# Segment cut for the two-block state scan moved from the decay tiles into the step-size buffer, with decay and copy scheduling adjusted

A Trainium2 kernel in raw Bass, reviewed for correctness before it was run.

## The reference

~~~python
import numpy as np
import jax
import jax.numpy as jnp
def _softmax(x, axis=-1):
    return jax.nn.softmax(x, axis=axis)
def _gelu(x):
    return jax.nn.gelu(x, approximate=True)
def _silu(x):
    return jax.nn.silu(x)
def _sigmoid(x):
    return jax.nn.sigmoid(x)
def _layernorm(x, axis=-1, eps=1e-05):
    m = jnp.mean(x, axis=axis, keepdims=True)
    v = jnp.var(x, axis=axis, keepdims=True)
    return (x - m) / jnp.sqrt(v + eps)
def _scatter_add(tgt, idx, src, axis=0):
    return tgt.at[idx].add(src)
def _segment_sum(src, seg, n):
    return jax.ops.segment_sum(src, seg, n)
kernel_name = 'mk_recurrent_d1_jaxref_r4_5c5fb3'
def setup_inputs(seed: int=0):
    np.random.seed(seed)
    _w = jnp.asarray
    def _L0_attn_setup():
        import jax, jax.numpy as jnp
        import numpy as np
        D_INNER, D_STATE, DT_RANK = (256, 16, 32)
        def _selective_scan(x, x_proj_w, dt_proj_w, dt_proj_b, A_log, Dp):
            A = -jnp.exp(A_log)
            dbc = jnp.einsum('bld,nd->bln', x, x_proj_w)
            delta, Bm, Cm = jnp.split(dbc, [DT_RANK, DT_RANK + D_STATE], axis=-1)
            delta = jax.nn.softplus(jnp.einsum('blr,dr->bld', delta, dt_proj_w) + dt_proj_b)
            deltaA = jnp.exp(delta[..., None] * A)
            BX = delta[..., None] * Bm[:, :, None, :] * x[..., None]
            def comb(e1, e2):
                a1, b1 = e1
                a2, b2 = e2
                return (a2 * a1, a2 * b1 + b2)
            _, hs = jax.lax.associative_scan(comb, (deltaA, BX), axis=1)
            y = jnp.einsum('blds,bls->bld', hs, Cm)
            return y + Dp * x
        key = jax.random.key(seed)
        ks = jax.random.split(key, 12)
        B, L = (4, 512)
        A_row = jnp.log(jnp.arange(1, D_STATE + 1, dtype=jnp.float32))
        A_log = jnp.tile(A_row[None, :], (D_INNER, 1))
        s = 0.02
        return {'x': jax.random.normal(ks[0], (B, L, D_INNER), jnp.float32), 'x_proj_w': jax.random.normal(ks[1], (DT_RANK + 2 * D_STATE, D_INNER), jnp.float32) * s, 'dt_proj_w': jax.random.normal(ks[2], (D_INNER, DT_RANK), jnp.float32) * DT_RANK ** (-0.5), 'dt_proj_b': jax.random.normal(ks[3], (D_INNER,), jnp.float32) * 0.1 - 4.0, 'A_log': A_log, 'D': jnp.ones((D_INNER,), jnp.float32), 'x_proj_b_w': jax.random.normal(ks[4], (DT_RANK + 2 * D_STATE, D_INNER), jnp.float32) * s, 'dt_proj_b_w': jax.random.normal(ks[5], (D_INNER, DT_RANK), jnp.float32) * DT_RANK ** (-0.5), 'dt_proj_b_b': jax.random.normal(ks[6], (D_INNER,), jnp.float32) * 0.1 - 4.0, 'A_b_log': A_log, 'D_b': jnp.ones((D_INNER,), jnp.float32)}
    _L0_attn_in = _L0_attn_setup()
    def _L0_ffn_setup():
        import jax, jax.numpy as jnp
        import numpy as np
        B, S, H = (8, 1024, 256)
        NAV = 128
        E = 8
        F = 2 * H
        key = jax.random.key(seed)
        ks = jax.random.split(key, 12)
        def w(k, shape, fan_in):
            return jax.random.normal(k, shape, dtype=jnp.float32) / np.sqrt(fan_in)
        return {'hidden_states': jax.random.normal(ks[0], (B, S, H), dtype=jnp.float32), 'Wp1': w(ks[1], (H, NAV), H), 'bp1': jnp.zeros((NAV,), jnp.float32), 'Wp2': w(ks[2], (NAV, E), NAV), 'bp2': jnp.zeros((E,), jnp.float32), 'W1': w(ks[3], (E, H, F), H), 'b1': jnp.zeros((E, F), jnp.float32), 'W2': w(ks[4], (E, F, H), F), 'b2': jnp.zeros((E, H), jnp.float32), 'Wo': w(ks[5], (H, H), H), 'bo': jnp.zeros((H,), jnp.float32)}
    _L0_ffn_in = _L0_ffn_setup()
    _d = {'L0_attn_x': _L0_attn_in['x'], 'L0_attn_x_proj_w': _L0_attn_in['x_proj_w'], 'L0_attn_dt_proj_w': _L0_attn_in['dt_proj_w'], 'L0_attn_dt_proj_b': _L0_attn_in['dt_proj_b'], 'L0_attn_A_log': _L0_attn_in['A_log'], 'L0_attn_D': _L0_attn_in['D'], 'L0_attn_x_proj_b_w': _L0_attn_in['x_proj_b_w'], 'L0_attn_dt_proj_b_w': _L0_attn_in['dt_proj_b_w'], 'L0_attn_dt_proj_b_b': _L0_attn_in['dt_proj_b_b'], 'L0_attn_A_b_log': _L0_attn_in['A_b_log'], 'L0_attn_D_b': _L0_attn_in['D_b'], 'L0_ffn_Wp1': _L0_ffn_in['Wp1'], 'L0_ffn_bp1': _L0_ffn_in['bp1'], 'L0_ffn_Wp2': _L0_ffn_in['Wp2'], 'L0_ffn_bp2': _L0_ffn_in['bp2'], 'L0_ffn_W1': _L0_ffn_in['W1'], 'L0_ffn_b1': _L0_ffn_in['b1'], 'L0_ffn_W2': _L0_ffn_in['W2'], 'L0_ffn_b2': _L0_ffn_in['b2'], 'L0_ffn_Wo': _L0_ffn_in['Wo'], 'L0_ffn_bo': _L0_ffn_in['bo']}
    _x0 = _d['L0_attn_x']
    _d['L0_attn_x'] = jax.random.normal(jax.random.fold_in(jax.random.key(seed), 1), (32, 512, 256), dtype=_x0.dtype)
    del _x0
    return _d
def reference(L0_attn_x, L0_attn_x_proj_w, L0_attn_dt_proj_w, L0_attn_dt_proj_b, L0_attn_A_log, L0_attn_D, L0_attn_x_proj_b_w, L0_attn_dt_proj_b_w, L0_attn_dt_proj_b_b, L0_attn_A_b_log, L0_attn_D_b, L0_ffn_Wp1, L0_ffn_bp1, L0_ffn_Wp2, L0_ffn_bp2, L0_ffn_W1, L0_ffn_b1, L0_ffn_W2, L0_ffn_b2, L0_ffn_Wo, L0_ffn_bo):
    def _L0_attn_ref(x, x_proj_w, dt_proj_w, dt_proj_b, A_log, D, x_proj_b_w, dt_proj_b_w, dt_proj_b_b, A_b_log, D_b):
        import jax, jax.numpy as jnp
        import numpy as np
        D_INNER, D_STATE, DT_RANK = (256, 16, 32)
        def _selective_scan(x, x_proj_w, dt_proj_w, dt_proj_b, A_log, Dp):
            A = -jnp.exp(A_log)
            dbc = jnp.einsum('bld,nd->bln', x, x_proj_w)
            delta, Bm, Cm = jnp.split(dbc, [DT_RANK, DT_RANK + D_STATE], axis=-1)
            delta = jax.nn.softplus(jnp.einsum('blr,dr->bld', delta, dt_proj_w) + dt_proj_b)
            deltaA = jnp.exp(delta[..., None] * A)
            BX = delta[..., None] * Bm[:, :, None, :] * x[..., None]
            def comb(e1, e2):
                a1, b1 = e1
                a2, b2 = e2
                return (a2 * a1, a2 * b1 + b2)
            _, hs = jax.lax.associative_scan(comb, (deltaA, BX), axis=1)
            y = jnp.einsum('blds,bls->bld', hs, Cm)
            return y + Dp * x
        y = _selective_scan(x, x_proj_w, dt_proj_w, dt_proj_b, A_log, D)
        xb = x[:, ::-1]
        yb = _selective_scan(xb, x_proj_b_w, dt_proj_b_w, dt_proj_b_b, A_b_log, D_b)
        return y + yb[:, ::-1]
    def _L0_ffn_ref(hidden_states, Wp1, bp1, Wp2, bp2, W1, b1, W2, b2, Wo, bo):
        import jax, jax.numpy as jnp
        import numpy as np
        B, S, H = (8, 1024, 256)
        NAV = 128
        E = 8
        F = 2 * H
        last = hidden_states[:, -1, :]
        logits = jax.nn.gelu(last @ Wp1 + bp1, approximate=False) @ Wp2 + bp2
        action_probs = jax.nn.softmax(logits, axis=-1)
        sel = jnp.argmax(action_probs, axis=-1)
        w1 = W1[sel]
        w2 = W2[sel]
        h = jax.nn.gelu(jnp.einsum('bsh,bhf->bsf', hidden_states, w1) + b1[sel][:, None, :], approximate=False)
        reasoned = jnp.einsum('bsf,bfh->bsh', h, w2) + b2[sel][:, None, :]
        out = reasoned @ Wo + bo
        return hidden_states + 0.3 * out
    x = L0_attn_x
    xn = _layernorm(x, axis=-1)
    s = _L0_attn_ref(xn, L0_attn_x_proj_w, L0_attn_dt_proj_w, L0_attn_dt_proj_b, L0_attn_A_log, L0_attn_D, L0_attn_x_proj_b_w, L0_attn_dt_proj_b_w, L0_attn_dt_proj_b_b, L0_attn_A_b_log, L0_attn_D_b)
    g = _silu(_L0_ffn_ref(xn, L0_ffn_Wp1, L0_ffn_bp1, L0_ffn_Wp2, L0_ffn_bp2, L0_ffn_W1, L0_ffn_b1, L0_ffn_W2, L0_ffn_b2, L0_ffn_Wo, L0_ffn_bo))
    x = x + s * g
    return x
_drawn_inputs = setup_inputs
def setup_inputs(seed=0):
    import zlib
    import numpy as np
    out = dict(_drawn_inputs(seed))
    spreads = {'L0_attn_D': (1.0, 0.2),
     'L0_attn_D_b': (1.0, 0.2),
     'L0_ffn_bp1': (0.0, 0.1),
     'L0_ffn_bp2': (0.0, 0.1),
     'L0_ffn_b1': (0.0, 0.774),
     'L0_ffn_b2': (0.0, 0.505),
     'L0_ffn_bo': (0.0, 0.496)}
    factors = {'L0_attn_x_proj_w': 8.0,
     'L0_attn_dt_proj_w': 8.0,
     'L0_attn_dt_proj_b': 8.0,
     'L0_attn_A_log': 8.0,
     'L0_attn_x_proj_b_w': 8.0,
     'L0_attn_dt_proj_b_w': 8.0,
     'L0_attn_dt_proj_b_b': 8.0,
     'L0_attn_A_b_log': 8.0}
    for name, (base, spread) in spreads.items():
        noise = np.random.default_rng([zlib.crc32(name.encode()), seed]).standard_normal(out[name].shape)
        drawn = base * np.exp(spread * noise) if base else spread * noise
        out[name] = jnp.asarray(drawn.astype(out[name].dtype))
    for name, factor in factors.items():
        out[name] = (out[name] * factor).astype(out[name].dtype)
    return out
~~~

## The kernel before

This version passed the check below.

Parts that the change does not touch are left out, as marked.

~~~python
import concourse.bass as bass
from concourse import mybir
from contextlib import ExitStack
def mamba_moe_block(nc, x, xw_f, dtw_f, dtb_f, alog_f, d_f, xw_b, dtw_b, dtb_b, alog_b, d_b,
                    wp1, bp1, wp2, bp2, w1, b1, w2, b2, wo, bo,
                    w2o_dram, bias_dram, b_dram, out):
    f32, bf16, u32 = mybir.dt.float32, mybir.dt.bfloat16, mybir.dt.uint32
    f32r = mybir.dt.float32r
    ALU, ACT = mybir.AluOpType, mybir.ActivationFunctionType
    NB, T, D = x.shape
    P = 128
    DT = D // P
    C = T // P
    N = alog_f.shape[1]
    R = dtw_f.shape[1]
    NE, _, F = w1.shape
    FT = F // P
    STEPS = 2 * N
    UNITS = 13
    RING = 4
    DSLOTS = 2
    HSLOTS = 4
    BRING, CRING, C_AHEAD = 6, 5, 3
    TSLOTS, XSLOTS = 3, 3
    MEAN, SCALE, SHIFT, NORM = 0, 1, 6, 6
    TRANS, XNT, PROJECT, HIGH, LOW = (6, 7), (8, 9), (8, 9), 11, 12
    B_TURN, B_COPY = 11, 13
    EXPAND, ABS = (14, 15, 24, 25), (16, 17, 26, 27)
    EXP, LN, SQUARE, RATIO = (18, 27), (19, 28), (20, 29), (21, 30)
    LOG1P, STEPSIZE, DX = (25, 36), (27, 39), (28, 43)
    DX_TURN, DX_COPY = (28, 29, 44, 45), (30, 31, 46, 47)
    FFN_IN, HIDDEN, GELU = (16, 16, 18, 18, 20, 20, 22, 22), (18, 20, 22, 24), 31
    FFN_OUT, GATE = (31, 31, 32, 32, 34, 34, 35, 35), (35, 38)
    FFN_OUT_FIRST, GATE_FIRST = (33, 33, 34, 34, 36, 36, 37, 37), (36, 38)
    Y_OUT, Y_RESIDUAL = 1, 3
    SKIP = {0: ((0, 0), (2, 0)), 1: ((0, 1), (1, 0), (1, 1), (2, 1)), 4: ((3, 0), (3, 1))}
    TURNED, SCALED_AT, TURN_LEAD = (5, 6, 8, 9, 11, 13, 14, 15, 22, 24, 26, 28, 30), (1, 2, 3, 4, 5, 7, 9, 10, 17, 19, 21, 23, 25), 3
    POOL_B = [s for s in range(STEPS) if s not in TURNED]
    POOL_C, C_LAG, ADD_LAG = (2, 4, 5, 7, 9, 10, 11, 12, 16, 18, 20, 22, 26, 27), 4, 2
    ON_DVE = [s for s in range(STEPS) if s not in POOL_C]
    NT, NBX, ND, NPC = len(TURNED), len(POOL_B), len(ON_DVE), len(POOL_C)
    ADDED = [s for i in range(STEPS + ADD_LAG) for s in ((i - ADD_LAG,) if i - ADD_LAG in POOL_C else ()) + ((i,) if i in ON_DVE else ())]
    FIRST_TURNED = [next(i for i, s in enumerate(TURNED) if s >= g * N) for g in range(2)]
    EDGED_SB = [s for s in TURNED if TURNED.index(s) - FIRST_TURNED[s // N] < TSLOTS]
    EDGED = [s for s in POOL_B if s % N < DSLOTS or s - DSLOTS in TURNED]
    AHEAD = {14: 22, 15: 24, 16: 26, 23: 28}
    EPS = 1e-5
    LN_SCALE, LN_SHIFT = 0.6110144853591919, 0.6499999761581421
    SQ_SCALE, SQ_SHIFT = 0.19103506207466125, -1.1882922649383545
    RATIO_SCALE, RATIO_SHIFT = -0.547777533531189, -0.11567272990942001
    ctx = ExitStack()
    with ctx:
        def sb(name, shape, dt=f32):
            return ctx.enter_context(nc.sbuf_tensor(name, shape, dt))
        def pb2(name, shape):
            return ctx.enter_context(nc.psum_tensor(name, shape, f32))
        def sem(name):
            return ctx.enter_context(nc.semaphore(name))
        ident = sb("ident", [P, P])
        selector = sb("selector", [P, 2 * N], f32r)
        ones_row = sb("ones_row", [1, P])
        eps = sb("eps", [P, 1])
        ln_shift = sb("ln_shift", [P, 1])
        sq_shift = sb("sq_shift", [P, 1])
# ... lines 65 to 69 left out
        alog = sb("alog", [P, 2, DT, N])
        rate = sb("rate", [P, 2, DT, N])
        dskip = sb("dskip", [P, 2, DT])
        dsum = sb("dsum", [P, DT])
# ... lines 74 to 120 left out
        dxb = sb("dxb", [P, XSLOTS, C, D])
        decay_sb = sb("decay_sb", [P, TSLOTS, DT, T])
        w1_sb = sb("w1_sb", [P, DT, F])
        w2o_sb = sb("w2o_sb", [P, FT, D])
# ... lines 125 to 134 left out
        og = sb("og", [P, C, D])
        xw_raw, xl, xnl, wp1_sb = (decay_sb[:, 0, 0, 0:D], decay_sb[0:NB, 0, 0, D:2 * D], decay_sb[0:NB, 0, 1, 0:D],
                                   decay_sb[:, 0, 1, D:2 * D].rearrange("p (k m) -> p k m", k=DT))
        dtw_raw = decay_sb[:, 1, 0, :].rearrange("p (g k m) -> p g k m", g=2, k=DT)
        wo_sb = decay_sb[:, 1, 1, :].rearrange("p (k n) -> p k n", k=DT)
        bo_row, bias_rest, bias_rest2 = dxb[0:1, 0, 0, :], dxb[0:NE, 0, 1, :], dxb[0:NE, 0, 2, :]
        w2_in = (w2o_sb, xres)
        w2T_sb = hc[:, 0, :, :]
        w2T = w2T_sb.rearrange("p a (j k f) -> p (a j) k f", k=DT, f=P)
        w2o_st = (og, zz)
        dps = [pb2("decay0", [P, DT, T]), pb2("decay1", [P, DT, T])]
        cps = pb2("c", [P, T])
        yps = pb2("y", [P, C, D])
        fps = pb2("front", [P, T])
        y_bank = [yps[:, 2 * h:2 * h + 2, :].rearrange("p c d -> p (c d)") for h in range(2)]
        w2T_ps, w2o_ps = y_bank, [[dps[a][:, h, :] for h in range(2)] for a in range(2)]
        router_ps, wx_ps, dtw_ps, bias_ps = cps, cps, fps, cps
        s_wload, s_rload = sem("weights_loaded"), sem("router_loaded")
        s_ident0, s_ident, s_const, s_sel = (sem(n) for n in ("ident0", "ident_ready", "const_ready", "sel_ready"))
        s_xwT, s_dtwT, s_wev, s_aexp, s_rate = (sem(n) for n in ("xw_turned", "dtw_turned", "projections_copied", "a_exp", "rate_ready"))
        s_rv, s_ra, s_rp = sem("router_dve"), sem("router_act"), sem("router_pe")
        s_sel_row = sem("expert_row_ready")
# ... lines 157 to 160 left out
        s_pf, s_hid = sem("front_unit_ready"), sem("hidden_copied")
        s_hi, s_lo = sem("high_done"), sem("low_done")
        s_abs, s_relu, s_ex, s_sq, s_lg = (sem(n) for n in ("abs_done", "relu_done", "ex_done", "square_done", "lg_done"))
        s_log1p, s_delta, s_dx = (sem(n) for n in ("log1p_done", "delta_done", "dx_done"))
        s_gelu, s_zz, s_gate = (sem(n) for n in ("gelu_done", "zz_done", "gate_done"))
        s_dbc, s_ratio = sem("dbc_moved"), sem("ratio_done")
        s_sqr = sem("newton_operands")
        s_nwt, s_xnwt = sem("newton_steps"), sem("router_newton_steps")
        s_wo, s_dsum = sem("wo_loaded"), sem("skip_weights_summed")
        s_w2, s_w2st = (sem("w2_loaded0"), sem("w2_loaded1")), (sem("w2o_stored0"), sem("w2o_stored1"))
        s_w2T, s_w2Tc, s_w2o, s_w2oc = (sem(n) for n in ("w2T_ready", "w2T_copied", "w2o_ready", "w2o_copied"))
        s_bias, s_biasc, s_biasst, s_b2T, s_dtz = (sem(n) for n in ("bias_ready", "bias_parts", "bias_stored", "b2T_loaded", "dtw_zeroed"))
        s_proj, s_bstored = sem("projected_copied"), sem("b_stored")
        s_bsb, s_bx = [sem(f"b_loaded{i}") for i in range(BRING)], sem("bx_done")
        s_decay, s_scan, s_cps, s_hc, s_red = (sem(n) for n in ("decay_done", "scan_done", "c_psum", "hc_done", "sum_states_done"))
        s_edge, s_diag = sem("segment_edges"), sem("skip_diagonal")
        s_edge_sb, s_decay_sb = sem("segment_edges_turned"), sem("decay_turned_done")
        s_csb, s_hcp = [sem(f"c_loaded{i}") for i in range(CRING)], sem("hc_pool_done")
        s_bturn, s_btok = sem("b_turned"), sem("b_tokens_copied")
        s_dxturn, s_dxT = sem("dx_turned"), sem("dx_tokens_copied")
        s_dxb, s_bxT = sem("dx_scaled"), sem("bx_turned")
        s_passed = sem("wait_passed")
        s_yg, s_out, s_store = sem("yg_done"), sem("out_done"), sem("stored")
        def wait(eng, s, value):
            if not isinstance(value, int) or value > 0:
                eng.wait_ge(s, value)
        def wait_alone(eng, s, value):
            if not isinstance(value, int) or value > 0:
                eng.wait_ge(s, value)
                eng.sem_inc(s_passed, 1)
        def on_dve(s):
            return sum(1 for v in ON_DVE if v < s)
        def on_pool(s):
            return sum(1 for v in POOL_C if v < s)
        def on_turn(s):
            return sum(1 for v in TURNED if v < s)
        def on_bx(s):
            return sum(1 for v in POOL_B if v < s)
        def added_through(row, s):
            if s < 0:
                row, s = row - 1, s + STEPS
            return row * STEPS + ADDED.index(s) + 1
        def rows(body):
            def run(eng):
                for row in range(NB):
                    body(row, row % 2, row == NB - 1)
            return run
        x_rows = x.rearrange("b (c p) d -> b p c d", p=P)
        out_rows = out.rearrange("b (c p) d -> b p c d", p=P)
# ... lines 210 to 213 left out
        def one(view, row):
            return view[row] if isinstance(row, int) else view[bass.ds(row, 1)].squeeze(0)
        block = ctx.enter_context(nc.Block())
        @block.sync
        def _(sp):
# ... lines 219 to 322 left out
            load_w2o(0, expert_of(0))
            def body(row, par, last):
                first, second_last = isinstance(row, int) and row == 0, isinstance(row, int) and row == NB - 2
                for s in range(STEPS):
                    if s in POOL_B:
                        j = on_bx(s) + BRING - 1
                        if j < NBX:
                            load_b(row, par, j)
                        elif not last:
                            load_b(row + 1, 1 - par, j - NBX)
                    if s - C_LAG in POOL_C:
                        i = on_pool(s - C_LAG) + C_AHEAD
                        if i < NPC:
                            load_c(row, par, i)
                        elif not last:
                            load_c(row + 1, 1 - par, i - NPC)
                    if s == 10:
                        if not first:
                            store(row - 1)
                        load_residual(row)
                        if not last:
                            load_expert(row + 1)
                    if s == 14 and not last:
                        if not second_last:
                            load_x(row + 2)
                        move_bc(row + 1, 1 - par)
            rows(body)(sp)
            store(NB - 1)
            sp.wait_ge(s_store, 16 * NB)
        @block.gpsimd
        def _(pool):
            nc.gpsimd.memset(dtw_raw[:, :, :, :], 0.0).then_inc(s_dtz, 1)
            nc.gpsimd.memset(ident[:, :], 0.0).then_inc(s_ident0, 1)
            nc.gpsimd.memset(ones_row[:, :], 1.0).then_inc(s_const, 1)
            nc.gpsimd.memset(eps[:, :], EPS).then_inc(s_const, 1)
            nc.gpsimd.memset(half_eps[:, :], -0.5 * EPS).then_inc(s_const, 1)
            nc.gpsimd.memset(sq_shift[:, :], SQ_SHIFT).then_inc(s_const, 1)
            nc.gpsimd.memset(ratio_shift[:, :], RATIO_SHIFT).then_inc(s_const, 1)
            nc.gpsimd.memset(ln_shift[:, :], LN_SHIFT).then_inc(s_const, 1)
            nc.gpsimd.memset(ones3[:, :], 1.0).then_inc(s_const, 1)
            pool.wait_ge(s_ident0, 1)
            nc.gpsimd.affine_select(out=ident[:, :], in_=ident[:, :], compare_op=ALU.not_equal, fill=1.0, base=0,
                                    pattern=[[-1, P]], channel_multiplier=1).then_inc(s_ident, 1)
            def step_x(row, par, g):
                pool.wait_ge(s_delta, row * 2 + g + 1)
                pool.wait_ge(s_xnT, row * 2 + 2)
                wait(pool, s_dxturn, (row - 1) * 2 * DT + g * DT + DT)
                nc.gpsimd.tensor_tensor(dx[:, g, :, :], delta[:, g * (1 + par), :, :], xnT[:, par, :, :], ALU.mult).then_inc(s_dx, 1)
            def log1p(row, g):
                pool.wait_ge(s_ratio, row * 2 + g + 1)
                nc.gpsimd.tensor_tensor(lg[:, :, :], lg[:, :, :], ex[:, g, :, :], ALU.mult).then_inc(s_log1p, 1)
            def step_size(row, par, g):
                pool.wait_ge(s_log1p, row * 2 + g + 1)
                pool.wait_ge(s_relu, row * 4 + 2 * g + 2)
                nc.gpsimd.tensor_tensor(delta[:, g * (1 + par), :, :], lg[:, :, :], delta[:, g * (1 + par), :, :], ALU.add).then_inc(s_delta, 1)
            def times_c(row, s):
                pool.wait_ge(s_scan, row * STEPS + s + 1)
                i = row * NPC + on_pool(s)
                pool.wait_ge(s_csb[i % CRING], i // CRING * 16 + 16)
                wait(pool, s_red, added_through(row, s - RING))
                nc.gpsimd.tensor_tensor(hc[:, s % RING, :, :], hs[:, s % HSLOTS, :, :],
                                        c_sb[:, i % CRING, :].unsqueeze(1).broadcast_to([P, DT, T]), ALU.mult).then_inc(s_hcp, 1)
            def times_b(row, s):
                g, i = s // N, row * NBX + on_bx(s)
                pool.wait_ge(s_bsb[i % BRING], i // BRING * 16 + 16)
                if s % N == 0:
                    pool.wait_ge(s_dx, row * 2 + g + 1)
                used = i - RING
                wait(pool, s_scan, used // NBX * STEPS + POOL_B[used % NBX] + 1)
                nc.gpsimd.tensor_tensor(bx[:, i % RING, :, :], dx[:, g, :, :],
                                        b_sb[:, i % BRING, :].unsqueeze(1).broadcast_to([P, DT, T]),
                                        ALU.mult).then_inc(s_bx, 1)
            def residual(row):
                pool.wait_ge(s_yg, row + 1)
                pool.wait_ge(s_xr, row * 16 + 16)
                nc.gpsimd.tensor_tensor(og[:, :, :], og[:, :, :], xres[:, :, :], ALU.add).then_inc(s_out, 1)
            def shift_of(row):
                wait_alone(pool, s_sqr, row * 3 + 3)
                wait(pool, s_xn, row * C)
                G = nc.gpsimd
                G.tensor_tensor(nwt[:, :], rsq[:, :], nvar[:, :], ALU.mult).then_inc(s_nwt, 1)
                wait_alone(pool, s_nwt, row * 3 + 1)
                G.tensor_scalar(nwt[:, :], nwt[:, :], 1.5, None, ALU.add).then_inc(s_nwt, 1)
                pool.wait_ge(s_nwt, row * 3 + 2)
                G.tensor_tensor(rs[:, :], nwt[:, :], rs[:, :], ALU.mult).then_inc(s_nwt, 1)
                pool.wait_ge(s_nwt, row * 3 + 3)
                G.tensor_tensor(shift[:, :], nmean[:, :], rs[:, :], ALU.mult).then_inc(s_shift, 1)
            def front(row, par, s):
                if s == SHIFT:
                    shift_of(row)
                if s in LOG1P:
                    log1p(row, LOG1P.index(s))
                if s in STEPSIZE:
                    step_size(row, par, STEPSIZE.index(s))
                if s in DX:
                    step_x(row, par, DX.index(s))
            shift_of(0)
            log1p(0, 0)
            step_size(0, 0, 0)
            step_x(0, 0, 0)
            def body(row, par, last):
                for s in range(STEPS):
                    if s in POOL_B:
                        times_b(row, s)
                    if s - C_LAG in POOL_C:
                        times_c(row, s - C_LAG)
                    front(row, par, s + STEPS)
                    if not last:
                        front(row + 1, 1 - par, s)
                    if s == Y_RESIDUAL and not (isinstance(row, int) and row == 0):
                        residual(row - 1)
            rows(body)(pool)
            residual(NB - 1)
        @block.scalar
        def _(act):
            A = nc.scalar.activation
            exp_ln = "natural_log_exp_and_others"
            act.preload_act_table_set(exp_ln)
            def normalise_scale(row):
                act.wait_ge(s_mv, row * C + C)
                wait(act, s_shift, row)
                A(lnv[:, :], mv[:, :, 1], ACT.Ln, bias=eps[:, :]).then_inc(s_ln, 1)
                A(nvar[:, :], mv[:, :, 1], ACT.Identity, scale=-0.5, bias=half_eps[:, :]).then_inc(s_sqr, 1)
                A(nmean[:, :], mv[:, :, 0], ACT.Identity, scale=-1.0).then_inc(s_sqr, 1)
                act.wait_ge(s_ln, row + 1)
                A(rs[:, :], lnv[:, :], ACT.Exp, scale=-0.5).then_inc(s_rs, 1)
                act.wait_ge(s_rs, row + 1)
                A(rsq[:, :], rs[:, :], ACT.Square).then_inc(s_sqr, 1)
            def normalise(row):
                act.wait_ge(s_shift, row + 1)
                wait(act, s_zz, row * 2)
                for c in range(C):
                    A(xn[:, c, :], xin[:, c, :], ACT.Identity, scale=rs[:, c:c + 1], bias=shift[:, c:c + 1]).then_inc(s_xn, 1)
            def copy_xnT(row, par, k):
                act.wait_ge(s_pf, row * UNITS + k + 1)
                if k == 0:
                    wait(act, s_red, (row - 1) * STEPS)
                    wait(act, s_dx, (row - 1) * 2)
                A(xnT[:, par, k, :], fps[:, :], ACT.Copy).then_inc(s_xnT, 1)
            def high_part(row):
# ... lines 463 to 475 left out
            def scale_dx(row, par, i):
# ... lines 477 to 482 left out
                for c in range(C):
                    A(dxb[:, (row * NT + i) % XSLOTS, c, :], dxT[:, g, c, :], ACT.Copy, scale=btok[:, par, c, g, n:n + 1]).then_inc(s_dxb, 1)
            def absolute(row, par, q):
                g, k = q // DT, q % DT
                act.wait_ge(s_pf, row * UNITS + 4 + q + (g * FT if row else 0))
                wait(act, s_log1p, (row - 1) * 2 + g + 1)
                bank = fps
                A(ex[:, g, k, :], bank[:, :], ACT.Abs, bias=dtb[:, g, k:k + 1]).then_inc(s_abs, 1)
                wait(act, s_dx, (row - 1) * 2 + 1 - g)
                wait(act, s_decay, DT * ((row - 1) * NBX + (1 - g) * (N - FIRST_TURNED[1])))
                wait(act, s_decay_sb, DT * ((row - 1) * NT + (1 - g) * FIRST_TURNED[1]))
                A(delta[:, g * (1 + par), k, :], bank[:, :], ACT.Relu, bias=dtb[:, g, k:k + 1]).then_inc(s_relu, 1)
            def exp_abs(row, g):
                act.wait_ge(s_abs, row * 4 + 2 * g + 2)
                A(ex[:, g, :, :], ex[:, g, :, :], ACT.Exp, scale=-1.0).then_inc(s_ex, 1)
            def log_one_plus(row, g):
                act.wait_ge(s_ex, row * 2 + g + 1)
                wait(act, s_delta, row * 2 + g)
                A(lg[:, :, :], ex[:, g, :, :], ACT.Ln, scale=LN_SCALE, bias=ln_shift[:, :]).then_inc(s_lg, 1)
            def square(row, g):
                act.wait_ge(s_lg, row * 2 + g + 1)
                A(lg[:, :, :], lg[:, :, :], ACT.Square, scale=SQ_SCALE, bias=sq_shift[:, :]).then_inc(s_sq, 1)
            def ratio(row, g):
                act.wait_ge(s_sq, row * 2 + g + 1)
                A(lg[:, :, :], lg[:, :, :], ACT.Square, scale=RATIO_SCALE, bias=ratio_shift[:, :]).then_inc(s_ratio, 1)
            def hidden(row, j):
                act.wait_ge(s_pf, row * UNITS + 6 + j + (0 if row else 2))
                if j == 0:
                    act.wait_ge(s_w1, row * 32 + 32)
                A(hT[:, j, :], fps[:, :], ACT.Identity, bias=b1_sb[:, j:j + 1]).then_inc(s_hid, 1)
            def gelu(row):
                act.wait_ge(s_hid, row * FT + FT)
# ... lines 515 to 555 left out
            act.wait_ge(s_rv, 2)
            A(xl_ln[:, :], xl_mv[:, 1:2], ACT.Ln, bias=eps[0:NB, :]).then_inc(s_ra, 1)
            act.wait_ge(s_ra, 1)
            A(xl_rs[:, :], xl_ln[:, :], ACT.Exp, scale=-0.5).then_inc(s_ra, 1)
            normalise(0)
            act.wait_ge(s_rv, 3)
            A(xnl[:, :], xl[:, :], ACT.Identity, scale=xl_rs[:, :], bias=xl_shift[:, :]).then_inc(s_ra, 1)
            copy_w2o(0, 0)
            copy_w2o(0, 1)
# ... lines 565 to 572 left out
            act.wait_ge(s_wload, 7 * 16)
            A(rate[:, :, :, :].rearrange("p a k n -> p (a k n)"), alog[:, :, :, :].rearrange("p a k n -> p (a k n)"),
              ACT.Exp).then_inc(s_aexp, 1)
            copy_w2o(2, 0)
            copy_w2o(2, 1)
# ... lines 578 to 580 left out
            act.wait_ge(s_rv, 6)
            A(lexp[:, :], router_ps[0:NB, 384:384 + NE], ACT.Exp, bias=lneg[:, :], accum_out=lsum[:, :]).then_inc(s_ra, 1)
            exp_abs(0, 0)
            log_one_plus(0, 0)
# ... lines 585 to 593 left out
            hidden(0, 0)
            hidden(0, 1)
            for h in range(2):
                copy_w2o(5, h)
            hidden(0, 2)
            log_one_plus(0, 1)
            square(0, 1)
            hidden(0, 3)
            ratio(0, 1)
            for h in range(2):
                copy_w2o(6, h)
            copy_dxT(0, 0)
            copy_dxT(0, 1)
            def decay_of(row, par, s, to, k):
                g, n = s // N, s % N
                later = 1 - g
                cols = slice(0, T) if k != later else slice(1, T) if g == 0 else slice(0, T - 1)
                return A(to[:, k, cols], delta[:, g * (1 + par), k, cols], ACT.Exp, scale=rate[:, g, k, n:n + 1])
            def cut_of(s, to):
                later, edge = (1, 0) if s < N else (0, T - 1)
                return A(to[:, later, edge:edge + 1], eps[:, :], ACT.Identity, scale=0.0)
            def make_decay(row, par, s):
                act.wait_ge(s_delta, row * 2 + s // N + 1)
                if s in TURNED:
                    i = row * NT + TURNED.index(s)
                    used = i - TSLOTS
                    wait(act, s_scan, used // NT * STEPS + TURNED[used % NT] + 1)
                    to = decay_sb[:, i % TSLOTS, :, :]
                    if s in EDGED_SB:
                        cut_of(s, to).then_inc(s_edge_sb, 1)
                    for k in range(DT):
                        decay_of(row, par, s, to, k).then_inc(s_decay_sb, 1)
                else:
                    wait(act, s_scan, row * STEPS + s - DSLOTS + 1)
                    to = dps[s % DSLOTS]
                    if s in EDGED:
                        cut_of(s, to).then_inc(s_edge, 1)
                    for k in range(DT):
                        decay_of(row, par, s, to, k).then_inc(s_decay, 1)
            act.wait_ge(s_rate, 1)
            act.wait_ge(s_w2oc, 2 * NE - 2)
            make_decay(0, 0, 0)
            for h in range(2):
                copy_w2o(NE - 1, h)
            act.wait_ge(s_w2oc, 2 * NE)
            make_decay(0, 0, 1)
            gelu(0)
            act.preload_act_table_set(exp_ln)
            def body(row, par, last):
                for s in range(STEPS):
                    if s in AHEAD:
                        make_decay(row, par, AHEAD[s])
                    drain(row, par, s + STEPS)
                    if not last and s != DX_COPY[0]:
                        drain(row + 1, 1 - par, s)
                    if s + DSLOTS < STEPS:
                        if s + DSLOTS not in AHEAD.values():
                            make_decay(row, par, s + DSLOTS)
                    elif not last:
                        make_decay(row + 1, 1 - par, s + DSLOTS - STEPS)
                    if not last and s == DX_COPY[0]:
                        drain(row + 1, 1 - par, s)
                    if s in SCALED_AT:
                        scale_dx(row, par, SCALED_AT.index(s))
                    front(row, par, s + STEPS)
                    if s == GELU:
                        silu(row)
                    if not last:
                        front(row + 1, 1 - par, s)
                    if s == GELU and not last:
                        act.preload_act_table_set(exp_ln)
            rows(body)(act)
        @block.vector
        def _(dve):
            V = nc.vector
            dve.wait_ge(s_ident, 1)
# ... lines 670 to 681 left out
            def gate_input(row, v):
# ... lines 683 to 685 left out
                V.scalar_tensor_tensor(zz[:, 2 * v:2 * v + 2, :], fps[:, :].rearrange("p (c d) -> p c d", c=2), 0.3,
                                       xn[:, 2 * v:2 * v + 2, :], ALU.mult, ALU.add).then_inc(s_zz, 1)
            def front(row, par, s):
                if s == MEAN:
                    mean_variance(row)
                if s == LOW:
                    low_part(row)
                at = GATE if row else GATE_FIRST
                if s in at:
                    gate_input(row, at.index(s))
            def output(row):
                dve.wait_ge(s_red, row * STEPS + STEPS)
                dve.wait_ge(s_gate, row + 1)
                wait(dve, s_store, row * 16)
                V.tensor_tensor(og[:, :, :], yps[:, :, :], zz[:, :, :], ALU.mult).then_inc(s_yg, 1)
            def times_c(row, s):
                dve.wait_ge(s_scan, row * STEPS + s + 1)
                dve.wait_ge(s_cps, row * ND + on_dve(s) + 1)
                wait(dve, s_red, added_through(row, s - RING))
                V.tensor_tensor(hc[:, s % RING, :, :], hs[:, s % HSLOTS, :, :],
                                cps[:, :].unsqueeze(1).broadcast_to([P, DT, T]), ALU.mult).then_inc(s_hc, 1)
            def scan(row, s):
                g, n = s // N, s % N
                u = slice(None) if g == 0 else slice(None, None, -1)
                if s in TURNED:
                    i = row * NT + TURNED.index(s)
                    dve.wait_ge(s_bxT, i + 1)
                    if s in EDGED_SB:
                        dve.wait_ge(s_edge_sb, row * len(EDGED_SB) + EDGED_SB.index(s) + 1)
                    dve.wait_ge(s_decay_sb, DT * i + DT)
                    data, factor = dps[s % DSLOTS][:, :, :], decay_sb[:, i % TSLOTS, :, :]
                else:
                    i = row * NBX + on_bx(s)
                    dve.wait_ge(s_bx, i + 1)
                    if s in EDGED:
                        dve.wait_ge(s_edge, row * len(EDGED) + EDGED.index(s) + 1)
                    dve.wait_ge(s_decay, DT * i + DT)
                    data, factor = bx[:, i % RING, :, :], dps[s % DSLOTS][:, :, :]
                used = s - HSLOTS
                if used % STEPS in POOL_C:
                    wait(dve, s_hcp, (row if used >= 0 else row - 1) * NPC + on_pool(used % STEPS) + 1)
                else:
                    wait(dve, s_hc, (row if used >= 0 else row - 1) * ND + on_dve(used % STEPS) + 1)
                V.tensor_tensor_scan(hs[:, s % HSLOTS, :, :].rearrange("p k t -> p (k t)")[:, u],
                                     factor.rearrange("p k t -> p (k t)")[:, u],
                                     data.rearrange("p k t -> p (k t)")[:, u], 0.0,
                                     ALU.mult, ALU.add).then_inc(s_scan, 1)
            def copy_w2T(e):
                for h in range(2):
                    dve.wait_ge(s_w2T, 2 * e + h + 1)
                    V.tensor_copy(w2T_sb[:, h, :], w2T_ps[h]).then_inc(s_w2Tc, 1)
# ... lines 737 to 749 left out
            dve.wait_ge(s_ra, 2)
            V.scalar_tensor_tensor(xl_nwt[:, 0:1], xl_mv[:, 1:2], EPS, xl_rs[:, :], ALU.add, ALU.mult).then_inc(s_xnwt, 1)
            dve.wait_ge(s_xnwt, 1)
            V.scalar_tensor_tensor(xl_nwt[:, 1:2], xl_nwt[:, 0:1], -0.5, xl_rs[:, :], ALU.mult, ALU.mult).then_inc(s_xnwt, 1)
            dve.wait_ge(s_xnwt, 2)
            V.scalar_tensor_tensor(xl_rs[:, :], xl_nwt[:, 1:2], 1.5, xl_rs[:, :], ALU.add, ALU.mult).then_inc(s_xnwt, 1)
            dve.wait_ge(s_xnwt, 3)
            V.scalar_tensor_tensor(xl_shift[:, :], xl_mv[:, 0:1], -1.0, xl_rs[:, :], ALU.mult, ALU.mult).then_inc(s_rv, 1)
            copy_w2T(1)
            dve.wait_ge(s_rp, 1)
            V.tensor_copy(xlT[:, :, :], router_ps[:, 0:DT * NB].rearrange("p (k b) -> p k b", k=DT)).then_inc(s_rv, 1)
            copy_w2T(2)
            low_part(0)
            dve.wait_ge(s_aexp, 1)
            V.tensor_scalar(rate[:, :, :, :].rearrange("p a k n -> p (a k n)"), rate[:, :, :, :].rearrange("p a k n -> p (a k n)"),
                            -1.0, None, ALU.mult).then_inc(s_rate, 1)
            V.tensor_tensor(dsum[:, :], dskip[:, 0, :], dskip[:, 1, :], ALU.add).then_inc(s_dsum, 1)
            dve.wait_ge(s_dsum, 1)
            for k in range(DT):
                V.tensor_scalar(dskip_diag[:, k, :], ident[:, :], dsum[:, k:k + 1], None, ALU.mult).then_inc(s_diag, 1)
            copy_w2T(3)
            dve.wait_ge(s_rp, 3)
            V.max(lmax[:, :], router_ps[0:NB, 384:384 + NE]).then_inc(s_rv, 1)
            dve.wait_ge(s_rv, 5)
            V.tensor_scalar(lneg[:, :], lmax[:, 0:1], -1.0, None, ALU.mult).then_inc(s_rv, 1)
            dve.wait_ge(s_ra, 5)
            V.reciprocal(lrec[:, :], lsum[:, :]).then_inc(s_rv, 1)
            dve.wait_ge(s_rv, 7)
            V.tensor_scalar(probs[:, :], lexp[:, :], lrec[:, 0:1], None, ALU.mult).then_inc(s_rv, 1)
            dve.wait_ge(s_rv, 8)
            V.max(pmax[:, :], probs[:, :]).then_inc(s_rv, 1)
# ... lines 781 to 794 left out
            for e in range(5, NE):
                copy_w2T(e)
            def body(row, par, last):
                for s in range(STEPS):
                    scan(row, s)
                    if s == 0 and row:
                        times_c(row - 1, STEPS - 1)
                    if s == Y_OUT and not (isinstance(row, int) and row == 0):
                        output(row - 1)
                    if s and s - 1 in ON_DVE:
                        times_c(row, s - 1)
                    front(row, par, s + STEPS)
                    if not last:
                        front(row + 1, 1 - par, s)
            rows(body)(dve)
# ... lines 810 to 812 left out
        def _(pe):
            M = nc.tensor.matmul
# ... lines 815 to 829 left out
            def turn_b(row):
# ... lines 831 to 834 left out
                ins.then_inc(s_bturn, 1)
            def turn_dx(row, i, last):
                g, half = i // 2, i % 2
                if half:
                    pe.wait_ge(s_dxT, row * 4 + i)
                else:
# ... lines 841 to 846 left out
                    else:
                        pe.wait_ge(s_btok, row + 2)
                    pe.wait_ge(s_dx, row * 2 + g + 1)
                for c in range(2):
                    for k in range(DT):
# ... lines 852 to 867 left out
            def ffn_in(row, par, j, k):
                if k == 0:
                    if j == 0:
                        pe.wait_ge(s_relu, row * 4 + (2 if row else 4))
                        pe.wait_ge(s_w1, row * 32 + 32)
                    else:
# ... lines 874 to 877 left out
            def ffn_out(row, part):
# ... lines 879 to 889 left out
                if half:
                    ins = M(to, ones3[:, :], bias3[:, :], start=False, stop=True)
                    if h:
                        ins.then_inc(s_pf, 1)
            def front(row, par, s, last=False):
                if s in TRANS:
                    transpose_xn(row, TRANS.index(s))
# ... lines 897 to 910 left out
            def turn_bx(row, i):
                s = TURNED[i]
                pe.wait_ge(s_dxb, row * C * NT + C * i + C)
                wait(pe, s_scan, row * STEPS + s - DSLOTS + 1)
                for k in range(DT):
                    for c in range(C):
# ... lines 917 to 1028 left out
            broadcast_c(0, 0, 0)
            pe.wait_ge(s_diag, DT)
            def body(row, par, last):
                for s in range(STEPS):
                    if s + 1 in ON_DVE:
# ... lines 1034 to 1048 left out
_INS = ["L0_attn_x", "L0_attn_x_proj_w", "L0_attn_dt_proj_w", "L0_attn_dt_proj_b", "L0_attn_A_log", "L0_attn_D",
# ... lines 1050 to 1052 left out
def kernel(**inputs):
# ... lines 1054 to 1058 left out
    for name in _INS:
        a = _np.ascontiguousarray(inputs[name])
        arrays[f"in_{name}_dram"] = a
        args.append(nc.dram_tensor(f"in_{name}_dram", a.shape, mybir.dt.from_np(a.dtype), kind="ExternalInput").ap())
    ne, f, d = inputs["L0_ffn_W2"].shape
    w2o = nc.dram_tensor("w2o_scratch", (ne, f, d), mybir.dt.float32, kind="Internal").ap()
    bias = nc.dram_tensor("bias_scratch", (ne, 3, d), mybir.dt.bfloat16, kind="Internal").ap()
    b = nc.dram_tensor("b_scratch", (2, 2, 2 * inputs["L0_attn_A_log"].shape[1], inputs["L0_attn_x"].shape[1]), mybir.dt.float32, kind="Internal").ap()
    out = nc.dram_tensor("out_0_dram", inputs["L0_attn_x"].shape, mybir.dt.float32, kind="ExternalOutput").ap()
# ... lines 1068 to 1071 left out
~~~

## The change

Each scan runs over two 128-channel blocks laid end to end, so the decay must be zero where the second block starts. Instead of writing that zero into individual decay tiles, the Pool engine now overwrites the one edge column of `delta` with a huge constant once `dx` has been formed, and every `Exp` then yields zero there by itself. The rate is clamped away from zero so that the product always underflows the exponential. This removes the small ScalarE edge writes and their two semaphores, and allows one more decay to be computed early, with `dx` copies and the residual add placed slightly later.

~~~diff
--- before.py
+++ after.py
@@ -26,25 +26,24 @@
     TRANS, XNT, PROJECT, HIGH, LOW = (6, 7), (8, 9), (8, 9), 11, 12
     B_TURN, B_COPY = 11, 13
     EXPAND, ABS = (14, 15, 24, 25), (16, 17, 26, 27)
     EXP, LN, SQUARE, RATIO = (18, 27), (19, 28), (20, 29), (21, 30)
-    LOG1P, STEPSIZE, DX = (25, 36), (27, 39), (28, 43)
+    LOG1P, STEPSIZE, DX, CUT = (25, 36), (27, 39), (28, 43), (29, 44)
     DX_TURN, DX_COPY = (28, 29, 44, 45), (30, 31, 46, 47)
     FFN_IN, HIDDEN, GELU = (16, 16, 18, 18, 20, 20, 22, 22), (18, 20, 22, 24), 31
     FFN_OUT, GATE = (31, 31, 32, 32, 34, 34, 35, 35), (35, 38)
     FFN_OUT_FIRST, GATE_FIRST = (33, 33, 34, 34, 36, 36, 37, 37), (36, 38)
-    Y_OUT, Y_RESIDUAL = 1, 3
+    Y_OUT, Y_RESIDUAL = 1, 4
     SKIP = {0: ((0, 0), (2, 0)), 1: ((0, 1), (1, 0), (1, 1), (2, 1)), 4: ((3, 0), (3, 1))}
     TURNED, SCALED_AT, TURN_LEAD = (5, 6, 8, 9, 11, 13, 14, 15, 22, 24, 26, 28, 30), (1, 2, 3, 4, 5, 7, 9, 10, 17, 19, 21, 23, 25), 3
     POOL_B = [s for s in range(STEPS) if s not in TURNED]
     POOL_C, C_LAG, ADD_LAG = (2, 4, 5, 7, 9, 10, 11, 12, 16, 18, 20, 22, 26, 27), 4, 2
     ON_DVE = [s for s in range(STEPS) if s not in POOL_C]
     NT, NBX, ND, NPC = len(TURNED), len(POOL_B), len(ON_DVE), len(POOL_C)
     ADDED = [s for i in range(STEPS + ADD_LAG) for s in ((i - ADD_LAG,) if i - ADD_LAG in POOL_C else ()) + ((i,) if i in ON_DVE else ())]
     FIRST_TURNED = [next(i for i, s in enumerate(TURNED) if s >= g * N) for g in range(2)]
-    EDGED_SB = [s for s in TURNED if TURNED.index(s) - FIRST_TURNED[s // N] < TSLOTS]
-    EDGED = [s for s in POOL_B if s % N < DSLOTS or s - DSLOTS in TURNED]
-    AHEAD = {14: 22, 15: 24, 16: 26, 23: 28}
+    NO_CARRY, LEAST_RATE = 1e34, 1e-30
+    AHEAD, AHEAD_NEXT = {14: 22, 15: 24, 16: 26, 23: 28, 26: 30}, {}
     EPS = 1e-5
     LN_SCALE, LN_SHIFT = 0.6110144853591919, 0.6499999761581421
     SQ_SCALE, SQ_SHIFT = 0.19103506207466125, -1.1882922649383545
     RATIO_SCALE, RATIO_SHIFT = -0.547777533531189, -0.11567272990942001
@@ -172,10 +171,9 @@
         s_bias, s_biasc, s_biasst, s_b2T, s_dtz = (sem(n) for n in ("bias_ready", "bias_parts", "bias_stored", "b2T_loaded", "dtw_zeroed"))
         s_proj, s_bstored = sem("projected_copied"), sem("b_stored")
         s_bsb, s_bx = [sem(f"b_loaded{i}") for i in range(BRING)], sem("bx_done")
         s_decay, s_scan, s_cps, s_hc, s_red = (sem(n) for n in ("decay_done", "scan_done", "c_psum", "hc_done", "sum_states_done"))
-        s_edge, s_diag = sem("segment_edges"), sem("skip_diagonal")
-        s_edge_sb, s_decay_sb = sem("segment_edges_turned"), sem("decay_turned_done")
+        s_cut, s_diag, s_decay_sb = sem("delta_cut"), sem("skip_diagonal"), sem("decay_turned_done")
         s_csb, s_hcp = [sem(f"c_loaded{i}") for i in range(CRING)], sem("hc_pool_done")
         s_bturn, s_btok = sem("b_turned"), sem("b_tokens_copied")
         s_dxturn, s_dxT = sem("dx_turned"), sem("dx_tokens_copied")
         s_dxb, s_bxT = sem("dx_scaled"), sem("bx_turned")
@@ -367,8 +365,12 @@
                 pool.wait_ge(s_delta, row * 2 + g + 1)
                 pool.wait_ge(s_xnT, row * 2 + 2)
                 wait(pool, s_dxturn, (row - 1) * 2 * DT + g * DT + DT)
                 nc.gpsimd.tensor_tensor(dx[:, g, :, :], delta[:, g * (1 + par), :, :], xnT[:, par, :, :], ALU.mult).then_inc(s_dx, 1)
+            def cut(row, par, g):
+                pool.wait_ge(s_dx, row * 2 + g + 1)
+                later, edge = (1, 0) if g == 0 else (0, T - 1)
+                nc.gpsimd.memset(delta[:, g * (1 + par), later, edge:edge + 1], NO_CARRY).then_inc(s_cut, 1)
             def log1p(row, g):
                 pool.wait_ge(s_ratio, row * 2 + g + 1)
                 nc.gpsimd.tensor_tensor(lg[:, :, :], lg[:, :, :], ex[:, g, :, :], ALU.mult).then_inc(s_log1p, 1)
             def step_size(row, par, g):
@@ -415,12 +417,15 @@
                 if s in STEPSIZE:
                     step_size(row, par, STEPSIZE.index(s))
                 if s in DX:
                     step_x(row, par, DX.index(s))
+                if s in CUT:
+                    cut(row, par, CUT.index(s))
             shift_of(0)
             log1p(0, 0)
             step_size(0, 0, 0)
             step_x(0, 0, 0)
+            cut(0, 0, 0)
             def body(row, par, last):
                 for s in range(STEPS):
                     if s in POOL_B:
                         times_b(row, s)
@@ -605,32 +610,21 @@
             copy_dxT(0, 0)
             copy_dxT(0, 1)
             def decay_of(row, par, s, to, k):
                 g, n = s // N, s % N
-                later = 1 - g
-                cols = slice(0, T) if k != later else slice(1, T) if g == 0 else slice(0, T - 1)
-                return A(to[:, k, cols], delta[:, g * (1 + par), k, cols], ACT.Exp, scale=rate[:, g, k, n:n + 1])
-            def cut_of(s, to):
-                later, edge = (1, 0) if s < N else (0, T - 1)
-                return A(to[:, later, edge:edge + 1], eps[:, :], ACT.Identity, scale=0.0)
+                return A(to[:, k, :], delta[:, g * (1 + par), k, :], ACT.Exp, scale=rate[:, g, k, n:n + 1])
             def make_decay(row, par, s):
-                act.wait_ge(s_delta, row * 2 + s // N + 1)
+                act.wait_ge(s_cut, row * 2 + s // N + 1)
                 if s in TURNED:
                     i = row * NT + TURNED.index(s)
                     used = i - TSLOTS
                     wait(act, s_scan, used // NT * STEPS + TURNED[used % NT] + 1)
-                    to = decay_sb[:, i % TSLOTS, :, :]
-                    if s in EDGED_SB:
-                        cut_of(s, to).then_inc(s_edge_sb, 1)
                     for k in range(DT):
-                        decay_of(row, par, s, to, k).then_inc(s_decay_sb, 1)
+                        decay_of(row, par, s, decay_sb[:, i % TSLOTS, :, :], k).then_inc(s_decay_sb, 1)
                 else:
                     wait(act, s_scan, row * STEPS + s - DSLOTS + 1)
-                    to = dps[s % DSLOTS]
-                    if s in EDGED:
-                        cut_of(s, to).then_inc(s_edge, 1)
                     for k in range(DT):
-                        decay_of(row, par, s, to, k).then_inc(s_decay, 1)
+                        decay_of(row, par, s, dps[s % DSLOTS], k).then_inc(s_decay, 1)
             act.wait_ge(s_rate, 1)
             act.wait_ge(s_w2oc, 2 * NE - 2)
             make_decay(0, 0, 0)
             for h in range(2):
@@ -642,17 +636,19 @@
             def body(row, par, last):
                 for s in range(STEPS):
                     if s in AHEAD:
                         make_decay(row, par, AHEAD[s])
+                    if s in AHEAD_NEXT and not last:
+                        make_decay(row + 1, 1 - par, AHEAD_NEXT[s])
                     drain(row, par, s + STEPS)
-                    if not last and s != DX_COPY[0]:
+                    if not last and s not in DX_COPY[:DT]:
                         drain(row + 1, 1 - par, s)
                     if s + DSLOTS < STEPS:
-                        if s + DSLOTS not in AHEAD.values():
+                        if s + DSLOTS not in AHEAD.values() and (row == 0 or s + DSLOTS not in AHEAD_NEXT.values()):
                             make_decay(row, par, s + DSLOTS)
                     elif not last:
                         make_decay(row + 1, 1 - par, s + DSLOTS - STEPS)
-                    if not last and s == DX_COPY[0]:
+                    if not last and s in DX_COPY[:DT]:
                         drain(row + 1, 1 - par, s)
                     if s in SCALED_AT:
                         scale_dx(row, par, SCALED_AT.index(s))
                     front(row, par, s + STEPS)
@@ -709,17 +705,13 @@
                 u = slice(None) if g == 0 else slice(None, None, -1)
                 if s in TURNED:
                     i = row * NT + TURNED.index(s)
                     dve.wait_ge(s_bxT, i + 1)
-                    if s in EDGED_SB:
-                        dve.wait_ge(s_edge_sb, row * len(EDGED_SB) + EDGED_SB.index(s) + 1)
                     dve.wait_ge(s_decay_sb, DT * i + DT)
                     data, factor = dps[s % DSLOTS][:, :, :], decay_sb[:, i % TSLOTS, :, :]
                 else:
                     i = row * NBX + on_bx(s)
                     dve.wait_ge(s_bx, i + 1)
-                    if s in EDGED:
-                        dve.wait_ge(s_edge, row * len(EDGED) + EDGED.index(s) + 1)
                     dve.wait_ge(s_decay, DT * i + DT)
                     data, factor = bx[:, i % RING, :, :], dps[s % DSLOTS][:, :, :]
                 used = s - HSLOTS
                 if used % STEPS in POOL_C:
@@ -761,9 +753,9 @@
             copy_w2T(2)
             low_part(0)
             dve.wait_ge(s_aexp, 1)
             V.tensor_scalar(rate[:, :, :, :].rearrange("p a k n -> p (a k n)"), rate[:, :, :, :].rearrange("p a k n -> p (a k n)"),
-                            -1.0, None, ALU.mult).then_inc(s_rate, 1)
+                            -1.0, -LEAST_RATE, ALU.mult, ALU.min).then_inc(s_rate, 1)
             V.tensor_tensor(dsum[:, :], dskip[:, 0, :], dskip[:, 1, :], ALU.add).then_inc(s_dsum, 1)
             dve.wait_ge(s_dsum, 1)
             for k in range(DT):
                 V.tensor_scalar(dskip_diag[:, k, :], ident[:, :], dsum[:, k:k + 1], None, ALU.mult).then_inc(s_diag, 1)
~~~

## The check

The check is the build for the chip, then a run in the instruction-level simulator with its race detector on. The run must end, and the outputs must be finite and agree with the reference within bounds. The ways it can end:

A. it passes
B. a data race: two accesses to the same memory (SBUF, PSUM or DRAM) that nothing orders, a PSUM bank conflict among them
C. a semaphore race: a wait that different increments can meet, or an increment or clear that is not ordered with a wait and can change what the wait sees
D. deadlock or hang: instructions wait on each other for ever, whether the build finds the cycle, the simulator stops, or the run times out
E. NaN or inf turns up in an output or on the way
F. wrong values: finite, but they differ from the reference by more than the check allows
G. a read of memory that was never written or still holds another tile's data, or an access out of bounds
H. the build refuses the kernel: no space, an operand or instruction that the hardware rules do not allow, or a check of the builder such as low-precision accumulation
I. the chip stops the program with an error

## The review, before the run

**`delta` edge column.** `step_x` reads the whole of `delta[:, g * (1 + par)]`, and `cut` overwrites one column of it. Both run on Pool, and `pool.wait_ge(s_dx, row * 2 + g + 1)` orders the read before the memset. The only reader shown that comes after the memset and before the slot is rewritten is `decay_of`, behind `act.wait_ge(s_cut, row * 2 + s // N + 1)`. `dx` is complete before the cut, so `bx` keeps its true edge value on both the Pool and the turned path.

**Overwriting the cut.** The next writer of a slot is the `Relu` in `absolute`. For g=0 it runs at steps 16 and 17 of the previous row's body. By then ScalarE has waited on `s_cut` for that slot in `make_decay(row, par, 0)`. For g=1 the slot alternates by row parity, so the previous cut belongs to row-2 and was waited on there. The waits on `s_decay` and `s_decay_sb` still cover the decay reads.

**`s_cut` counts.** The prologue gives 1. `CUT` index 1 falls at step 44-32=12 of row 0 and gives 2. `CUT` index 0 for row 1 falls at step 29 of row 0 and gives 3. That is row*2+g+1 in Pool order, with one incrementing engine. The last row still gets its g=1 cut through `front(row, par, s + STEPS)`.

**Deadlock, g=1.** The first g=1 decay is `AHEAD[14] = 22` on ScalarE at step 14. It needs Pool at step 12, where `times_b(row, 12)` waits for its `s_bsb` load and for scan 3, and `step_x` precedes it at step 11. Nothing there needs ScalarE at step 14 or later.

**Deadlock, g=0.** `make_decay(row + 1, ..., 0)` at step 30 needs Pool step 29. There `times_b(29)` waits for scan 21, and `step_x` ran at step 28.

**Moved drain.** At step 31, `drain(row + 1)` with its `copy_dxT` now follows `make_decay(row + 1, ..., 1)`, which needs scan 31.
- Scan 31 needs decay 31 (ScalarE step 29), bx 31 and the Pool product of step 27 (both Pool step 31).
- It also follows `times_c(29)` on VectorE, whose broadcast is PE step 28.
- PE at step 29 waits for the first `dx` copy, which needs only scan 30.
- None of these wants the second copy, so no cycle closes in the visible code. This place deserves the least trust, since the bodies of `drain` and the PE loop are elided.

**`AHEAD` 26:30.** Step 30 is turned index 12, so its ring predecessor is index 9, step 24. The wait is scan ≥ row*32+25. Decay 27, issued at ScalarE step 25, already waited for row*32+26. Turned decays stay in index order, so `s_decay_sb` counts still match. `AHEAD_NEXT` is empty, so its branches do nothing.

**Scan position.** Forward order meets block 1 at column 0. Reversed order meets block 0 at column T-1. `later, edge = (1, 0) if g == 0 else (0, T - 1)` matches both. Every decay tile is now written in full, so a tile overwritten by turned bx needs no edge repair.

**Numerics.** `A_log` is scaled by 8, so rates run from -1 to about -16^8 = -4.3e9. At n=4 the product 65536·1e34 already exceeds the fp32 maximum and becomes -inf inside the activation. The Trainium skill's page "ScalarE: Activation LUTs" gives `Exp` of -inf as 0, so the stored decay is a finite 0. Bias is zero and the rate is finite, so no inf-inf or 0·inf arises. The smallest clamped rate gives -1e-30·1e34 = -1e4, whose exponential is also 0. The clamp changes no real rate.

**Residual.** `Y_RESIDUAL` 4 still follows VectorE's `output` at step 1 and precedes the store at step 10. The `s_yg` and `s_xr` waits are unchanged.

**Build.** The two-operation `tensor_scalar` with `mult` and `min` is an ordinary form. The memset writes [P,1] fp32 in SBUF. Every visible use of `s_edge`, `s_edge_sb`, `EDGED` and `EDGED_SB` is removed.

Chances: A 0.87, B 0.03, C 0.01, D 0.03, E 0.02, F 0.02, G 0.01, H 0.01, I 0.00.

Forecast: A

## The result

The version produced NaN or inf.

~~~text
NonfiniteError: dt.float32@delta_set+512:[[3072, 128], [1, 512]]_scaled_and_biased has 128 nonfinite elements, 0.1953125%
~~~

## The repair

A later version passed the same check. Against the failing version:

~~~diff
--- before.py
+++ after.py
@@ -35,19 +35,19 @@
     Y_OUT, Y_RESIDUAL = 1, 4
     SKIP = {0: ((0, 0), (2, 0)), 1: ((0, 1), (1, 0), (1, 1), (2, 1)), 4: ((3, 0), (3, 1))}
     TURNED, SCALED_AT, TURN_LEAD = (5, 6, 8, 9, 11, 13, 14, 15, 22, 24, 26, 28, 30), (1, 2, 3, 4, 5, 7, 9, 10, 17, 19, 21, 23, 25), 3
     POOL_B = [s for s in range(STEPS) if s not in TURNED]
     POOL_C, C_LAG, ADD_LAG = (2, 4, 5, 7, 9, 10, 11, 12, 16, 18, 20, 22, 26, 27), 4, 2
     ON_DVE = [s for s in range(STEPS) if s not in POOL_C]
     NT, NBX, ND, NPC = len(TURNED), len(POOL_B), len(ON_DVE), len(POOL_C)
     ADDED = [s for i in range(STEPS + ADD_LAG) for s in ((i - ADD_LAG,) if i - ADD_LAG in POOL_C else ()) + ((i,) if i in ON_DVE else ())]
     FIRST_TURNED = [next(i for i, s in enumerate(TURNED) if s >= g * N) for g in range(2)]
-    NO_CARRY, LEAST_RATE = 1e34, 1e-30
+    NO_CARRY, LEAST_RATE = 1e20, 1e-16
     AHEAD, AHEAD_NEXT = {14: 22, 15: 24, 16: 26, 23: 28, 26: 30}, {}
     EPS = 1e-5
     LN_SCALE, LN_SHIFT = 0.6110144853591919, 0.6499999761581421
     SQ_SCALE, SQ_SHIFT = 0.19103506207466125, -1.1882922649383545
     RATIO_SCALE, RATIO_SHIFT = -0.547777533531189, -0.11567272990942001
     ctx = ExitStack()
     with ctx:
         def sb(name, shape, dt=f32):
             return ctx.enter_context(nc.sbuf_tensor(name, shape, dt))
~~~

## Why

**Where the message points.** The fault is the size of the constant in `NO_CARRY, LEAST_RATE = 1e34, 1e-30`, set against the rates that multiply it. The failing operand is `delta_set+512:[[3072, 128], [1, 512]]`: 128 partitions, 512 columns, starting 512 elements in. The declaration of `delta` is among the lines left out. A row of 3072 elements nevertheless fits three slots of DT·T = 2·512, which matches the index `g * (1 + par)`, whose largest value is 2. Offset 512 is then slot 0, block k=1, which a decay reads when g=0.

For g=0, `cut` writes `later, edge = (1, 0)`, that is, block 1, column 0. One bad column in each of 128 partitions is 128 of 65536 elements, which is the reported 0.1953125%. The suffix `_scaled_and_biased` names the value after the activation's scale and bias and before `Exp`.

**The arithmetic.** `setup_inputs` multiplies `L0_attn_A_log` by 8. It was log(n+1) for every channel, so the rate at index n is −(n+1)^8. `decay_of` uses `scale=rate[:, g, k, n:n + 1]` on the cut column, which holds 1e34:

- n=0: 1·1e34 = 1e34, finite.
- n=1: 256·1e34 = 2.56e36, finite.
- n=2: 6561·1e34 = 6.56e37, finite.
- n=3: 65536·1e34 = 6.55e38, above the fp32 maximum of about 3.4e38, so −inf.

Every partition has the same rate row, so all 128 overflow together.

**When it happens.** The prologue makes decays 0 and 1. In row 0, body step 0 makes decay 2 and step 1 makes decay 3 through `make_decay(row, par, s + DSLOTS)`. Decay 3 is therefore the first with an overflowing product. Its k=0 half has no cut column, and its k=1 half is the access in the message. The message does not print n or the row; both follow from this count if the run stopped at the first such access.

**Why the earlier version was clean.** It left the edge column out of the `Exp` and wrote the zero with a separate `Identity` activation at scale 0.0. No huge number ever met a rate.

**The repair.** Its one changed line is `NO_CARRY, LEAST_RATE = 1e20, 1e-16`.

- `NO_CARRY = 1e20` removes the fault. The largest rate is 16^8 = 4294967296, so the largest product is about 4.3e29, which is finite. The smallest drawn rate, 1, gives −1e20, whose exponential is still 0.
- `LEAST_RATE = 1e-16` keeps the least product at 1e20·1e-16 = 1e4, as it was at 1e34·1e-30. With 1e-30 left in place, a rate that small would give a product of 1e-10 and a decay near 1. The drawn rates are all at least 1 in size, so the clamp does not act on them. Changing `NO_CARRY` alone should also remove this message (not run).

This is a real cure for the overflow: the product now stays in range for every rate from 1e-16 up to about 3.4e18. The zero that reaches the decay tile is the same one that `Exp` of −inf would give, so the repair changes an intermediate value and not the intended result.

The `s_cut` ordering, the moved `dx` copies, `AHEAD` with 26: 30 and `Y_RESIDUAL = 4` have nothing to do with it. They are unchanged in the version that passed.

**Not settled.** No run shows whether the failing version's outputs would have been finite and correct had the simulator gone on past this value.

## On a chip

Probably harmless on a chip: the Trainium skill's page "ScalarE: Activation LUTs" says that special values are handled after the scale and bias, and that `Exp` of −inf was measured to give 0, so the decay tile would hold the intended zero. On that account only the simulator's finiteness check on the intermediate objects; no chip run of this kernel is shown.

## The review in hindsight

The review named the cause and chose another letter. It wrote that "the product 65536·1e34 already exceeds the fp32 maximum and becomes -inf inside the activation", which fits the nonfinite value reported. What went wrong is stopping at the next step, which is right about the stored value: "gives `Exp` of -inf as 0, so the stored decay is a finite 0".

Stopping there takes for granted that only stored results are tested for finiteness. Case E covers NaN or inf on the way as well, and the simulator tests the scaled and biased operand itself. Having computed a certain −inf inside the activation, the review still gave E a chance of 0.02.

There is also an index slip. It says "At n=4", but in the code `n = s % N` starts at 0, and 65536 = 4^8 belongs to n=3.

Its ordering, counting and deadlock arguments reached the right conclusions on the lines shown: the repaired version keeps all of those lines and passed.

## What to carry to other kernels

When a sentinel constant replaces an explicit zero or mask, multiply it by the largest and the smallest factor that the real inputs produce, and require every intermediate to stay finite, not only the stored result. The simulator here rejects a nonfinite value after an activation's scale and bias, even where the function would map it to 0. Choose a sentinel and the clamp paired with it together: their product must still saturate the function, and the sentinel times the largest factor must stay well below 3.4e38.
